# A change to a kernel

A Trainium2 kernel in raw Bass. Each change is traced through the code before it is run; then its result is given, and at the end why.

## The inputs

From the reference program:

~~~python
kernel_name = 'mk_gps_d1_gnn_r8_82fce6'
~~~

The reference program's inputs, by name, type and shape:

~~~text
x: float32 [6250, 256]
src: int32 [106250]
dst: int32 [106250]
edge_attr_16: float32 [106250, 16]
L0_gnn_W1: float32 [256, 256]
L0_gnn_att_src1: float32 [8, 32]
L0_gnn_att_dst1: float32 [8, 32]
L0_gnn_W_e1: float32 [16, 256]
L0_gnn_att_e1: float32 [8, 32]
L0_gnn_b1: float32 [256]
L0_gnn_W2: float32 [256, 256]
L0_gnn_att_src2: float32 [8, 32]
L0_gnn_att_dst2: float32 [8, 32]
L0_gnn_W_e2: float32 [16, 256]
L0_gnn_att_e2: float32 [8, 32]
L0_gnn_b2: float32 [256]
L0_mix_W_qkv: float32 [256, 768]
L0_mix_b_qkv: float32 [768]
L0_mix_W_out: float32 [256, 256]
L0_mix_b_out: float32 [256]
L0_ffn_router_w1: float32 [256, 128]
L0_ffn_router_b1: float32 [128]
L0_ffn_router_w2: float32 [128, 6]
L0_ffn_router_b2: float32 [6]
L0_ffn_expert_w1: float32 [6, 256, 256]
L0_ffn_expert_b1: float32 [6, 256]
L0_ffn_expert_w2: float32 [6, 256, 256]
L0_ffn_expert_b2: float32 [6, 256]
L0_ffn_expert_w3: float32 [6, 256, 256]
L0_ffn_expert_b3: float32 [6, 256]
~~~

## The kernel

This version passes the check below. Parts that the changes do not touch are left out, as marked.

~~~python
from contextlib import ExitStack
import numpy as np
import concourse.bass as bass
from concourse import mybir
F32 = mybir.dt.float32
BF16 = mybir.dt.bfloat16
I32 = mybir.dt.int32
U32 = mybir.dt.uint32
ALU = mybir.AluOpType
ACT = mybir.ActivationFunctionType
AX = mybir.AxisListType
P = 128
N = 6250
E = 106250
F = 256
H = 8
C = F // H
D_EDGE = 16
NEXP = 6
NB = 50
NP = NB * P
GT = P // H
NG = -(-E // (P * GT))
T = NG * GT
EP = T * P
ROW = F + 2 * H
NPC = 3 * H
TW = F + H + NPC // 2
L = 2 * T
NFIX = -(-T // P)
WIN = P + 1
# ... lines 32 to 49 left out
def build(nc, x, src_t, dst_t, dst_g, first_row, last_row, fix_t, fix_next, edge_b, W1, W2, att, we, cols, Wqkv, bqkv, Wout, rw1, rb1, rw2, rb2, ew1, eb1, ew2, eb2, ew3, eb3, out):
    with ExitStack() as top:
        def sb(name, shape, dt=F32, ctx=top):
            return ctx.enter_context(nc.sbuf_tensor(name, shape, dt))
        def pb(name, shape, ctx):
            return ctx.enter_context(nc.psum_tensor(name, shape, F32))
        def sem(name, ctx):
            return ctx.enter_context(nc.semaphore(name))
        table = [nc.dram_tensor(f"table{l}", (NP + l * NFIX * P, TW), F32).ap() for l in range(2)]
        node = nc.dram_tensor("node", (NP + NFIX * P, MW), F32).ap()
# ... lines 60 to 63 left out
        base = nc.dram_tensor("base", (NP, F), F32).ap()
        ident = sb("ident", [P, P])
        acc = sb("acc", [P, 2, NP])
# ... lines 67 to 70 left out
        parts = sb("parts", [P, T, 2, 2])
        src_sb = sb("src_sb", [P, T + GT], I32)
        rel = sb("rel", [P, T])
        islast = sb("islast", [P, T])
        first_sb = sb("first_sb", [1, T], I32)
        row_iota = sb("row_iota", [P, P])
# ... lines 77 to 95 left out
        colw = sb("colw", [P, NB, 2])
# ... lines 97 to 99 left out
        first(nc, sb, pb, sem, locals())
        for layer in range(2):
            edges(nc, sb, pb, sem, locals())
            if layer == 0:
                join(nc, sb, pb, sem, locals())
# ... lines 105 to 107 left out
        last_join(nc, sb, pb, sem, locals())
# ... lines 109 to 113 left out
        dispatch(nc, sb, pb, sem, locals())
        experts(nc, sb, pb, sem, locals())
def pieces_of(eng, row, high, rest):
    exact, parts = row[..., F + H:ROW], row[..., F + H:TW].bitcast(BF16)
# ... lines 118 to 125 left out
def first(nc, sb, pb, sem, v):
    ident, wext, wedge, gbias, cst = v["ident"], v["wext"], v["wedge"], v["gbias"], v["cst"]
    begins, ends_sep, ends_same = v["begins"], v["ends_sep"], v["ends_same"]
    src_sb, rel, islast = v["src_sb"], v["rel"], v["islast"]
    row_iota, hsel, wkq, bkq, vw, vwi = (v[k] for k in ("row_iota", "hsel", "wkq", "bkq", "vw", "vwi"))
    mvs, rstd, negm, colw, bvwk = v["mvs"], v["rstd"], v["negm"], v["colw"], v["bvwk"]
    x, table, turned_x, marks, rel_rows = v["x"], v["table"][0], v["turned_x"], v["marks"], v["rel_rows"]
    NGQ = NG // 4
    with ExitStack() as ctx:
        def tmp(name, shape, dt=F32):
            return sb("t_" + name, shape, dt, ctx)
# ... lines 137 to 151 left out
        cols = tmp("cols", [P, 8])
# ... lines 153 to 239 left out
        def _(pool):
            nc.gpsimd.iota(pcol[:], pattern=[[0, 1]], base=0, channel_multiplier=1).then_inc(s["iota"], 1)
            nc.gpsimd.iota(irow[:], pattern=[[1, P]], base=0, channel_multiplier=0).then_inc(s["iota"], 1)
            nc.gpsimd.iota(ihead[:].rearrange("p a (h c) -> p a h c", c=C), pattern=[[4, 2], [1, 4], [0, C]],
                           base=0, channel_multiplier=0).then_inc(s["iota"], 1)
            nc.gpsimd.iota(inode[:], pattern=[[P, NB]], base=0, channel_multiplier=1).then_inc(s["iota"], 1)
# ... lines 246 to 248 left out
            nc.gpsimd.memset(ones[:], 1.0).then_inc(s["iota"], 1)
            pool.wait_ge(s["iota"], 5)
# ... lines 251 to 262 left out
        def _(vec):
            def numbers():
                vec.wait_ge(s["iota"], 5)
# ... lines 266 to 290 left out
            def distances():
# ... lines 292 to 306 left out
                nc.vector.tensor_tensor(rel[:], dst_sb[:], first_b[:], ALU.subtract).then_inc(s["rel"], 1)
# ... lines 308 to 412 left out
        def _(act):
            act.dma_start(wext[:, :, 0, 0:F], v["W1"].rearrange("(a p) f -> p a f", p=P)).then_inc(s["w"], 16)
            act.dma_start(att1[:], v["att"][0:2].unsqueeze(0).broadcast_to((P, 2, F))).then_inc(s["w"], 16)
# ... lines 416 to 426 left out
            def rows(n):
# ... lines 428 to 430 left out
                for b in range(2):
                    op = nc.scalar.activation(row[:, n % RR, b, 0:ROW], ps_row[n % 2][b][:, 0:ROW], ACT.Copy)
# ... lines 433 to 446 left out
        def _(pe):
# ... lines 448 to 467 left out
            def distances():
                pe.wait_ge(s["rel"], 1)
                for b in range(NFIX):
                    m = min(P, T - b * P)
                    last = nc.tensor.transpose(late[b // 4][0:m, b % 4 * P:b % 4 * P + P], rel[:, b * P:b * P + m], ident[:])
# ... lines 473 to 481 left out
            def products():
# ... lines 483 to 489 left out
                for a in range(2):
                    for b in range(2):
                        last = nc.tensor.matmul(late[0][:, F + a:F + a + 1], wo[:, b, a * P:a * P + P], cols[:, 6 + b:7 + b],
# ... lines 493 to 505 left out
def edges(nc, sb, pb, sem, v):
    layer = v["layer"]
    ident, acc, ends = v["ident"], v["acc"], v["ends"]
    x, marks, turned_x, squares, base_rows = v["x"], v["marks"], v["turned_x"], v["squares"], v["base"]
    wkq, bkq, vw, vwi, kvw, bvwk = (v[k] for k in ("wkq", "bkq", "vw", "vwi", "kvw", "bvwk"))
    rstd, negm, colw, kx, ksums, qs = (v[k] for k in ("rstd", "negm", "colw", "kx", "ksums", "qs"))
# ... lines 512 to 518 stand in the diff
        idx = tmp("idx", [P, 2, GT], I32)
        rows = [tmp(f"rows{q}", [P, GT, TW]) for q in range(2)]
# ... lines 521 to 527 stand in the diff
        xT = tmp("xT", [P, 2, 2, P])
        xr = tmp("xr", [P, 2, F])
        if layer == 0:
            xc = tmp("xc", [P, F])
            kq = tmp("kq", [P, 2 * F])
            k2 = tmp("k2", [P, F])
            q2 = tmp("q2", [P, 2, F])
            q4 = tmp("q4", [P, F])
            k2r = tmp("k2r", [P, F])
            k4 = tmp("k4", [P, F])
            k2s = tmp("k2s", [P, 1])
            kcols = tmp("kcols", [P, NB, 4])
            inv = tmp("inv", [P, 2])
        else:
            q2 = tmp("q2", [P, 2, F])
# ... lines 543 to 551 left out
        less = tmp("less", [P, P])
        tot = tmp("tot", [P, P])
        prob = tmp("prob", [P, P])
        msg = tmp("msg", [P, RM, F])
        ps_al = pb(f"e{layer}_ps_al", [P, 512], ctx)
# ... lines 557 to 564 stand in the diff
                 "mark0", "mark1", "x0", "x1", "xT0", "xT1")
        if layer == 0:
            names += ("kq", "kqc", "xc", "k2", "q2", "inv", "k2r", "kx", "cols", "qo0", "qo1")
        else:
            names += ("q20", "q21", "q2T", "q2c", "mix", "base", "bo0", "bo1", "kxs", "kxT", "kxc", "kv", "kvw")
        s = {n: sem(f"e{layer}_{n}", ctx) for n in names}
        s_on = sem(f"e{layer}_on", ctx)
# ... lines 572 to 574 left out
        def _(sp):
            def fetch(g, q, i):
                sp.wait_ge(s["scores"], g + 1)
                sp.dma_start(relb[:, q], v["rel_rows"][bass.ds(g * GT, GT), :].unsqueeze(0).broadcast_to((P, GT, P))
                             ).then_inc(s[f"rel{q}"], 16)
                sp.dma_start(eattr[:, q], v["edge_b"][:, bass.ds(g * 2, 2), :]).then_inc(s[f"eattr{q}"], 16)
            def fetch_marks(g, q):
                if not isinstance(g, int) or g >= 2:
                    sp.wait_ge(s["prob"], g - 1)
                sp.dma_start(mark[:, q], marks[bass.ds(g, 1)].rearrange("a k h e -> (a k h) e").rearrange("p (m e) -> p m e", m=2)
                             ).then_inc(s[f"mark{q}"], 16)
            def step(g, q, i):
                fetch(g, q, i)
                if not isinstance(g, int) or g >= 1:
                    fetch_marks(g - 1, 1 - q)
            for g in range(4):
                step(g, g % 2, g // 2)
                if g == 0:
                    sp.dma_start(dst_score[:], table[0:NP, F + H:TW].rearrange("(b p) f -> p b f", p=P)).then_inc(s["pieces"], 16)
            for i in range(2, NG // 2):
                for q in range(2):
                    step(2 * i + q, q, i)
            fetch_marks(NG - 1, 1)
        @block.gpsimd
        def _(pool):
            pool.sem_inc(s_on, 1)
            def gather(g, q):
                pool.wait_ge(s["idx"], g + 1)
                for k in range(GT):
                    pool.wait_ge(s["msg"], 16 * g + k + 1)
                    nc.gpsimd.indirect_dma_start(
                        out=rows[q][:, k, :], out_offset=None, in_=table[0:NP],
                        in_offset=bass.IndirectOffsetOnAxis(ap=idx[:, q, k:k + 1], axis=0)).then_inc(s[f"rows{q}"], 16)
            for i in range(0, NG // 2):
                for q in range(2):
# ... lines 610 to 622 stand in the diff
                    if g > 0:
                        vec.wait_ge(s["part"], 3 * g)
                elif r == 1:
                    vec.wait_ge(s["scores"], g + 2)
                else:
                    vec.wait_ge(s["part"], 3 * g + r - 1)
                for far, number in enumerate((v["pcolf"], v["pfar"])):
                    op = nc.vector.tensor_scalar(hotT[:, r % 2, far], relb[:, q, 4 * r:4 * r + 4, :], number[:, 0:1], None,
                                                 ALU.is_equal)
                op.then_inc(s["hotT"], 1)
# ... lines 633 to 641 stand in the diff
                nc.vector.tensor_copy(idx[:, q, :], src_sb[:, bass.ds(g * GT, GT)]).then_inc(s["idx"], 1)
            def leaky(g, q, i, more=True):
                vec.wait_ge(s[f"rows{q}"], 256 * i + 256)
                if more:
                    indices(g + 2, q)
                vec.wait_ge(s["scores"], g + 3)
# ... lines 648 to 659 left out
            def less_highest(g, q):
# ... lines 661 to 663 left out
                nc.vector.tensor_copy(ends[:, bass.ds(g, 1), :, 0:1].rearrange("p a b c -> p (a b c)"), seg[:, 0:P:P - 1])
            def running(g, q):
                vec.wait_ge(s["ex"], g + 2)
                nc.vector.tensor_tensor_scan(run[q], mark[:, q, 1, 0:P], ex[q],
                                             0.0, ALU.mult, ALU.add)
                vec.drain()
            def whole(g, q):
                nc.vector.tensor_tensor_scan(tot[:, ::-1], mark[:, q, 0, 1:P + 1][:, ::-1], run[q][:, ::-1], -BIG, ALU.add, ALU.max)
                vec.drain()
                nc.vector.tensor_copy(ends[:, bass.ds(g, 1), :, 1:2].rearrange("p a b c -> p (a b c)"), tot[:, 0:P:P - 1])
                nc.vector.tensor_single_scalar(run[q], tot[:], 1e-16, ALU.add)
                vec.drain()
            def inverse(q):
                nc.vector.reciprocal(seg[:], run[q])
                vec.drain()
            def probability(g, q):
                if not isinstance(g, int) or g > 0:
                    vec.wait_ge(s["probT"], g)
# ... lines 682 to 687 stand in the diff
                nc.vector.tensor_single_scalar(k2s[:], k2s[:], EPS_DIV, ALU.add)
                vec.drain()
                nc.vector.reciprocal(inv[:, 0:1], k2s[:])
                vec.drain()
                nc.vector.tensor_tensor(inv[:, 1:2], inv[:, 0:1], rstd[:, bass.ds(g, 1)], ALU.mult).then_inc(s["inv"], 1)
            def keys_sums():
                vec.wait_ge(s["cols"], NB + 1)
                nc.vector.tensor_reduce(ksums[:, 0:4], kcols[:].rearrange("p g c -> p c g"), AX.X, ALU.add)
            def mixed(g, q, i):
                vec.wait_ge(s["mix"], g + 1)
                vec.wait_ge(s[f"x{q}"], 16 * i + 16)
                if not isinstance(g, int) or g >= 2:
                    vec.wait_ge(s[f"bo{q}"], 16 * i)
                nc.vector.tensor_tensor(base[:, q], ps_b[:, 0:F], xr[:, q], ALU.add)
                vec.drain()
                nc.vector.scalar_tensor_tensor(base[:, q], ps_b[:, F:2 * F], qs[:, 3, bass.ds(g, 1)], base[:, q],
                                               ALU.mult, ALU.add).then_inc(s["base"], 1)
# ... lines 705 to 721 left out
                                                        ALU.mult, ALU.add)
                op.then_inc(s["kvw"], 1)
            def step(g, q, i, softmax=True, ahead=True):
                n, p = g + 1, 1 - q
                block_too = not isinstance(g, int) or g < NB
# ... lines 727 to 742 stand in the diff
                        highest(n, p, i if p == 1 else i + 1)
                    if softmax and k == 8:
                        less_highest(n, p)
                    if softmax and k == 10:
                        running(n, p)
                    if softmax and k == 11:
                        whole(n, p)
                    if softmax and k == 12:
                        inverse(p)
# ... lines 752 to 759 stand in the diff
            if layer == 0:
# ... lines 761 to 768 stand in the diff
            less_highest(0, 0)
            running(0, 0)
            whole(0, 0)
            inverse(0)
            probability(0, 0)
            for r in range(4):
                turned_hots(1, 1, r, 0)
            if layer == 1:
                key_values()
            for i in range(0, NG // 2 - 1):
                step(2 * i, 0, i)
                step(2 * i + 1, 1, i)
            step(NG - 2, 0, NG // 2 - 1, ahead=False)
            step(NG - 1, 1, NG // 2 - 1, softmax=False, ahead=False)
            if layer == 0:
                keys_sums()
        @block.scalar
        def _(act):
            first = [act.alloc_register(f"e{layer}_act{k}") for k in range(GT)]
# ... lines 788 to 799 stand in the diff
                    if layer == 0:
                        act.wait_ge(s["xc"], g)
                act.dma_start(xT[:, q], turned_x[bass.ds(i, 1), :, :, q * P:q * P + P].rearrange("a p b n -> (a p) b n")
                             ).then_inc(s[f"xT{q}"], 16)
                act.dma_start(xr[:, q], x[bass.ds(g * P, P), :]).then_inc(s[f"x{q}"], 16)
                if layer == 1:
                    act.dma_start(q2[:, q], squares[bass.ds(g * P, P), :]).then_inc(s[f"q2{q}"], 16)
            def store_block(g, q):
                if layer == 0:
                    act.wait_ge(s["q2"], g + 1)
                    act.dma_start(squares[bass.ds(g * P, P), :], q2[:, q]).then_inc(s[f"qo{q}"], 16)
                else:
                    act.wait_ge(s["base"], g + 2)
                    act.dma_start(base_rows[bass.ds(g * P, P), :], base[:, q]).then_inc(s[f"bo{q}"], 16)
            def rows_centred(g, q, i):
                act.wait_ge(s[f"x{q}"], 16 * i + 16)
                act.wait_ge(s["kx"], g + 1)
# ... lines 817 to 823 stand in the diff
                nc.scalar.activation(k2[:], kq[:, F:2 * F], ACT.Square, accum_out=k2s[:]).then_inc(s["k2"], 1)
                if not isinstance(g, int) or g >= 2:
                    act.wait_ge(s[f"qo{q}"], 16 * i)
                nc.scalar.activation(q2[:, q], kq[:, 0:F], ACT.Square, accum_out=qs[:, 0, bass.ds(g, 1)]).then_inc(s["q2"], 1)
                act.wait_ge(s["q2"], g + 1)
                nc.scalar.activation(q4[:], q2[:, q], ACT.Square, accum_out=qs[:, 1, bass.ds(g, 1)])
            def keys_scaled(g):
                act.wait_ge(s["inv"], g + 1)
                nc.scalar.activation(k2r[:], k2[:], ACT.Copy, scale=inv[:, 1:2])
                nc.scalar.activation(k4[:], k2[:], ACT.Square, scale=inv[:, 0:1]).then_inc(s["k2r"], 1)
            def squares_turned(g):
                act.wait_ge(s["q2T"], g + 1)
                nc.scalar.activation(q2T[:], ps_a[:, 0:2 * P].rearrange("p (a n) -> p a n", a=2), ACT.Copy).then_inc(s["q2c"], 1)
            def step(g, q, i, softmax=True):
                act.reg_load(first, first_sb[0:1, bass.ds(g * GT, GT)])
# ... lines 839 to 866 stand in the diff
            fetch_block(0, 0, 0)
            if layer == 1:
                act.wait_ge(s["kxT"], 1)
                nc.scalar.activation(kxT[:], ps_a[:].rearrange("p (b c) -> p b c", b=2), ACT.Copy).then_inc(s["kxc"], 1)
            exps(0, 0)
            step(0, 0, 0)
            step(1, 1, 0)
            for i in range(1, NG // 2 - 2):
                step(2 * i, 0, i)
# ... lines 876 to 885 stand in the diff
        def _(pe):
            at_block = [pe.alloc_register(f"e{layer}_pe{k}") for k in range(GT)]
            def scores(g, q, r, i):
                if r == 0:
                    if not isinstance(g, int) or g > 0:
                        pe.wait_ge(s["less"], g)
                    pe.wait_ge(s["pieces"], 16)
                    pe.wait_ge(s[f"eattr{q}"], 16 * i + 16)
                    for a in range(2):
                        nc.tensor.matmul(parts_al[:, H * a:H * a + H, 0:H], eattr[:, q, a, :],
                                         wedge[:, layer], start=(a == 0), stop=False,
                                         skip_group_check=True)
                    pe.reg_load(at_block, v["block_sb"][0:1, bass.ds(g * GT, GT)])
                pe.wait_ge(s["hotT"], 4 * g + r + 1)
                for k in range(4):
                    m = 4 * r + k
                    b = pe.snap(at_block[m], min_val=0, max_val=N // P)
                    for far in range(2):
                        op = nc.tensor.matmul(parts_al[:, m, :], hotT[:, r % 2, far, k, :],
                                              pieces[:, bass.ds(b + far, 1), :].rearrange("p a c -> p (a c)"), start=False,
                                              stop=(r == 3 and k == 3 and far == 1), skip_group_check=True)
                op.then_inc(s["scores" if r == 3 else "part"], 1)
            def turn_alpha(g):
                pe.wait_ge(s["leaky"], g + 1)
                nc.tensor.transpose(turned_al, lr[:], ident[:]).then_inc(s["turned"], 1)
# ... lines 911 to 938 stand in the diff
            def turn_squares(g, q, i):
                pe.wait_ge(s[f"q2{q}"], 16 * i + 16)
                pe.wait_ge(s["q2c"], g + 1)
                for a in range(2):
                    op = nc.tensor.transpose(ps_a[:, a * P:a * P + P], q2[:, q, a * P:a * P + P], ident[:])
                op.then_inc(s["q2T"], 1)
            def mix(g, q, i):
# ... lines 946 to 948 left out
                for a in range(2):
                    nc.tensor.matmul(ps_b[:, 0:F], xT[:, q, a, :], vwi[:, a, :], start=(a == 0), stop=(a == 1),
                                     skip_group_check=True)
                for a in range(2):
                    op = nc.tensor.matmul(ps_b[:, F:2 * F], q2T[:, a, :], kvw[:, a, :], start=(a == 0), stop=(a == 1),
                                          skip_group_check=True)
                op.then_inc(s["mix"], 1)
            def step(g, q, i, softmax=True, ahead=True):
# ... lines 957 to 982 stand in the diff
                pe.wait_ge(s["xc"], 1)
                for a in range(2):
                    op = nc.tensor.matmul(ps_b[:, a * F:a * F + F], ident[:], xc[:], start=(a == 0), stop=False, skip_group_check=True)
                op.then_inc(s["kx"], 1)
            else:
                pe.sem_inc(s["q2c"], 1)
                pe.sem_inc(s["base"], 1)
                pe.wait_ge(s["kxs"], 1)
                for b in range(2):
                    for a in range(2):
                        op = nc.tensor.transpose(ps_a[:, b * F + a * P:b * F + a * P + P], kxs[:, a, b * P:b * P + P], ident[:])
# ... lines 994 to 996 left out
            if layer == 1:
# ... lines 998 to 1005 left out
            if layer == 1:
                pe.wait_ge(s["kvw"], 1)
            step(0, 0, 0)
            step(1, 1, 0)
            for i in range(1, NG // 2 - 1):
                step(2 * i, 0, i)
                step(2 * i + 1, 1, i)
            step(NG - 2, 0, NG // 2 - 1, ahead=False)
            step(NG - 1, 1, NG // 2 - 1, softmax=False, ahead=False)
def join(nc, sb, pb, sem, v):
    acc, ends, parts = v["acc"], v["ends"], v["parts"]
# ... lines 1017 to 1020 left out
    with ExitStack() as ctx:
        def tmp(name, shape, dt=F32):
            return sb(f"j_{name}", shape, dt, ctx)
# ... lines 1024 to 1027 left out
        ex, weight = fwd, mx
# ... lines 1029 to 1031 left out
        total = tmp("total", [P, 2, T])
# ... lines 1033 to 1040 left out
        ps = [pb(f"j_{q}", [P, 512], ctx) for q in range(4)]
        ps_row = [[pb(f"j_row{q}{k}", [P, 512], ctx) for k in range(2)] for q in range(2)]
        names = ("pick", "picked", "less", "ex", "weight", "inv", "spread", "taken", "total", "hT", "row", "rowc",
# ... lines 1044 to 1049 left out
        def _(sp):
            def store(n, q):
                sp.wait_ge(s["split"], n + 1)
                sp.dma_start(result[bass.ds(n * CH, CH), 0:TW].rearrange("(b p) f -> p b f", p=P), row[:, q]
# ... lines 1054 to 1059 left out
        def _(pool):
# ... lines 1061 to 1069 left out
            nc.gpsimd.tensor_tensor(ksums[:, 4:6], ksums[:, 2:4], cst[:, 1:2].broadcast_to((P, 2)), ALU.pow)
# ... lines 1071 to 1081 left out
        def _(pe):
# ... lines 1083 to 1102 left out
            pe.sem_inc(s["row"], 2)
# ... lines 1104 to 1110 left out
            def spreads(half):
                for f in range(4):
                    pe.wait_ge(s["taken" if half else "picked"], f + 1 if half else f + 5)
# ... lines 1114 to 1121 left out
            for half in range(2):
                for f in range(2):
                    pe.wait_ge(s["taken"], 4 + 2 * half + f + 1)
# ... lines 1125 to 1127 left out
            for f in range(NFIX):
# ... lines 1129 to 1131 left out
                slot, k = divmod(f % 4, 2)
# ... lines 1133 to 1140 left out
        def _(act):
# ... lines 1142 to 1166 left out
            act.sem_inc(s["on"], 1)
            act.sem_inc(s["rowc"], 2)
# ... lines 1169 to 1174 left out
            nc.scalar.activation(ex[:], top[:], ACT.Exp).then_inc(s["ex"], 1)
# ... lines 1176 to 1178 left out
            for h in range(2):
                act.wait_ge(s["total"], h + 1)
                op = nc.scalar.activation(fixT[:, h, :], total[:, h, :], ACT.Relu, bias=gbias[:, 0, h:h + 1])
            op.then_inc(s["fixT"], 1)
            for f in range(NFIX):
                n = min(P, T - f * P)
                slot, k = divmod(f % 4, 2)
                act.wait_ge(s["fix"], f + 1)
                nc.scalar.activation(fix[0:n, f, 0:ROW], ps_row[slot][k][0:n, 0:ROW], ACT.Copy).then_inc(s["fixc"], 1)
        @block.vector
        def _(vec):
# ... lines 1190 to 1196 left out
            vec.wait_ge(s["ex"], 1)
# ... lines 1198 to 1206 left out
            for half in range(2):
                for f in range(4):
                    vec.wait_ge(s["spread"], 4 * half + f + 1)
                    nc.vector.tensor_tensor(
                        a[:, f * Q:f * Q + Q].rearrange("p (t e) -> p t e", e=2),
                        ps[f][:, 0:Q].rearrange("p (t e) -> p t e", e=2),
                        parts[:, f * Q // 2:f * Q // 2 + Q // 2, half, :], ALU.mult).then_inc(s["taken"], 1)
# ... lines 1214 to 1216 left out
            for half in range(2):
# ... lines 1218 to 1221 left out
                op.then_inc(s["total"], 1)
# ... lines 1223 to 1227 left out
def last_join(nc, sb, pb, sem, v):
    acc, ends, parts, fix, node, base = v["acc"], v["ends"], v["parts"], v["fix"], v["node"], v["base"]
    ident, hsel, gbias, row_iota, cst, logits = v["ident"], v["hsel"], v["gbias"], v["row_iota"], v["cst"], v["logits"]
# ... lines 1231 to 1240 left out
    with ExitStack() as ctx:
        def tmp(name, shape, dt=F32):
            return sb(f"l_{name}", shape, dt, ctx)
# ... lines 1244 to 1247 left out
        ex, weight, inv = fwd, mx, sm[:, 0:T]
        a = tmp("a", [P, L])
        b = tmp("b", [P, 2, L])
        total = a[:].rearrange("p (h t) -> p h t", h=2)
# ... lines 1252 to 1260 left out
        at = tmp("at", [P, 3, NFIX])
# ... lines 1262 to 1270 left out
        ps = [pb(f"l_{q}", [P, 512], ctx) for q in range(4)]
# ... lines 1272 to 1313 left out
        def _(pool):
# ... lines 1315 to 1328 left out
            for m in range(NS):
# ... lines 1330 to 1336 left out
                nc.gpsimd.tensor_tensor(rows[:, :, 0:F], rows[:, :, 0:F], rows[:, :, F:2 * F], ALU.add).then_inc(s["sum"], 1)
# ... lines 1338 to 1341 left out
        def _(pe):
# ... lines 1343 to 1351 left out
            def spread(j):
                if j < 4:
                    pe.wait_ge(s["picked"], 8)
                else:
                    pe.wait_ge(s["taken"], j - 3)
# ... lines 1357 to 1401 left out
            def logit(m):
# ... lines 1403 to 1405 left out
                if kind == "fix":
                    pe.wait_ge(s["total"], 1)
                for k in range(blocks):
                    at = (2 * c + k) * NEXP
                    op = nc.tensor.matmul((ps_l if kind == "row" else ps[1])[0:n, at:at + NEXP], rhT[:, m % 2, k * P:k * P + n], rw2[:], start=True, stop=True,
                                          skip_group_check=True)
                op.then_inc(s["lg"], 1)
            def replace():
                pe.wait_ge(s["scaled"], 1)
                pe.wait_ge(s["total"], 1)
# ... lines 1416 to 1440 left out
        def _(act):
# ... lines 1442 to 1444 left out
            act.dma_start(rb2[:], v["rb2"].rearrange("(a f) -> a f", a=1).broadcast_to((P, NEXP))).then_inc(s["small"], 16)
# ... lines 1446 to 1460 left out
            def rows(m):
# ... lines 1462 to 1466 left out
                nc.scalar.activation(place(m)[:, :, 0:F], ps_row[0:n, 0:blocks * F].rearrange("p (k f) -> p k f", k=blocks),
                                     ACT.Copy).then_inc(s["rowc"], 1)
# ... lines 1469 to 1487 left out
            for m in range(NS + 4):
# ... lines 1489 to 1492 left out
                if m == 0:
                    act.wait_ge(s["less"], 1)
                    nc.scalar.activation(ex[:], top[:], ACT.Exp).then_inc(s["ex"], 1)
                if m == AT - 2:
                    act.wait_ge(s["total"], 1)
# ... lines 1498 to 1507 left out
        def _(vec):
# ... lines 1509 to 1529 left out
            def weights():
                vec.wait_ge(s["picked"], 8)
                vec.wait_ge(s["ex"], 1)
# ... lines 1533 to 1543 left out
            def products(half):
                for f in range(4):
                    j = 4 * half + f
                    vec.wait_ge(s["spread"], j + 1)
                    nc.vector.tensor_tensor(
                        a[:, f * Q:f * Q + Q].rearrange("p (t e) -> p t e", e=2),
                        ps[j % 4][:, 0:Q].rearrange("p (t e) -> p t e", e=2),
                        parts[:, f * Q // 2:f * Q // 2 + Q // 2, half, :], ALU.mult).then_inc(s["taken"], 1)
# ... lines 1552 to 1555 left out
            def whole():
                for j in range(8, 12):
# ... lines 1558 to 1561 left out
                    op.then_inc(s["taken"], 1)
                vec.wait_ge(s["taken"], 12)
                vec.sem_inc(s["total"], 1)
# ... lines 1565 to 1575 left out
            def moments(m):
                n, blocks = lanes(m)
                vec.wait_ge(s["sum"], m + 1)
# ... lines 1579 to 1630 left out
def dispatch(nc, sb, pb, sem, v):
    row_iota, logits, node, fix, fix_put = v["row_iota"], v["logits"], v["node"], v["fix"], v["fix_put"]
    who, owner = v["who"], v["owner"]
    RING = 3
    NQ = -(-NR // 4)
    with ExitStack() as ctx:
        def tmp(name, shape, dt=F32):
            return sb("d_" + name, shape, dt, ctx)
# ... lines 1639 to 1664 left out
        iota = tmp("iota", [P, P], BF16)
# ... lines 1666 to 1677 left out
        s_iota, s_less, s_ex, s_gap, s_e, s_sel, s_ps, s_hot, s_scaled, s_used, s_who, s_weight, s_stored, s_in, s_put = (
            sem("d_" + n, ctx) for n in ("iota", "less", "ex", "gap", "e", "sel", "ps", "hot", "scaled", "used", "who",
# ... lines 1680 to 1693 left out
        def _(pool):
            nc.gpsimd.iota(pcol[:], pattern=[[0, 1]], base=0, channel_multiplier=1).then_inc(s_iota, 1)
            nc.gpsimd.iota(nodei[:], pattern=[[P, NB]], base=1, channel_multiplier=1).then_inc(s_iota, 1)
            nc.gpsimd.iota(it[:], pattern=[[TH, 2], [1, TH]], base=0, channel_multiplier=0).then_inc(s_iota, 1)
# ... lines 1698 to 1743 left out
        def _(vec):
# ... lines 1745 to 1843 left out
            for c in range(NQ):
                n, q, at = of_chunk(c), c % RING, 4 * c
# ... lines 1846 to 1851 left out
                nc.vector.tensor_tensor(
                    lane[:, q, 0:2 * n, :], iota[:].unsqueeze(1).broadcast_to((P, 2 * n, P)),
                    halff[:, 0, at:at + n, :].rearrange("p b j -> p (b j)").unsqueeze(2).broadcast_to((P, 2 * n, P)),
                    ALU.is_equal).then_inc(s_hot, 1)
# ... lines 1856 to 1874 left out
def experts(nc, sb, pb, sem, v):
# ... lines 1876 to 1880 left out
    with ExitStack() as ctx:
        def tmp(name, shape, dt=F32):
            return sb("x_" + name, shape, dt, ctx)
# ... lines 1884 to 1946 left out
        def _(act):
            regs = [act.alloc_register(f"x_act{k}") for k in range(RY)]
            act.sem_inc(s["ytc"], 2)
            act.sem_inc(s["h1c"], 2)
# ... lines 1951 to 1969 left out
        def _(vec):
            regs = [vec.alloc_register(f"x_vec{k}") for k in range(RY + 3)]
            def weights(k, e):
                nc.vector.tensor_copy(w[:, k % 2].rearrange("p m a f -> p m (a f)"),
                                      ew[:, 0:2, bass.ds(e, 1)].rearrange("p m e a f -> p m (e a f)")).then_inc(s["w"], 1)
# ... lines 1975 to 2007 left out
            vec.sem_inc(s["h2c"], 2)
            vec.sem_inc(s["oc"], 2)
# ... lines 2010 to 2016 left out
        def _(pe):
# ... lines 2018 to 2063 left out
            pe.sem_inc(s["h1"], 2)
            pe.sem_inc(s["h2"], 2)
            pe.sem_inc(s["o"], 1)
# ... lines 2067 to 2108 left out
~~~

## The check

Each version is built for the chip and then run in the instruction-level simulator with its race detector on. The run must end, and the outputs must be finite and agree with the reference within bounds. A version can fail by a data race, a semaphore race, a deadlock, NaN or inf, wrong values, a read of memory that it has not written, or a refusal by the build. The simulator fills memory that was never written with NaN and refuses most reads of bytes that still belong to an earlier tile.

## Change 1, to the kernel above

~~~diff
--- before.py
+++ after.py
@@ -512,7 +512,8 @@
     parts, src_sb, rel, islast = v["parts"], v["src_sb"], v["rel"], v["islast"]
     first_sb, row_iota, wedge = v["first_sb"], v["row_iota"], v["wedge"]
     table = v["table"][layer]
-    RM = 8
+    RM = 14
+    RH = 5
     with ExitStack() as ctx:
         def tmp(name, shape, dt=F32):
             return sb(f"e{layer}_{name}", shape, dt, ctx)
@@ -521,7 +522,7 @@
         dst_score = tmp("dst_score", [P, NB, NPC // 2])
         pieces = dst_score[:].bitcast(BF16)
         eattr = tmp("eattr", [P, 2, 2, P])
-        hot = tmp("hot", [P, 2, GT, WIN])
+        hot = tmp("hot", [P, RH, 4, P])
         hotT = tmp("hotT", [P, 2, 2, 4, P], BF16)
         relb = tmp("relb", [P, 2, GT, P], BF16)
         mark = tmp("mark", [P, 2, 2, WIN], BF16)
@@ -557,8 +558,9 @@
         ps_pr = [pb(f"e{layer}_ps_pr{q}", [P, 512], ctx) for q in range(2)]
         parts_al = ps_al[:, 0:NPC * GT].rearrange("p (k x) -> p k x", k=GT)
         turned_al = ps_al[:, NPC * GT:NPC * GT + P]
-        run, ex, iota = ([ps[:, P * c:P * c + P] for ps in ps_pr] for c in (0, 1, 3))
-        ps_sum = [pb(f"e{layer}_ps_sum{q}", [P, 2, F], ctx) for q in range(3)]
+        run, ex = ([ps[:, P * c:P * c + P] for ps in ps_pr] for c in (0, 1))
+        ps_cols, iota = ps_pr[0][:, 3 * P:3 * P + 4], ps_pr[1][:, 3 * P:4 * P]
+        ps_sum = [pb(f"e{layer}_ps_sum{q}", [P, 2, 2, P], ctx) for q in range(3)]
         ps_a, ps_b = (pb(f"e{layer}_ps_{n}", [P, 512], ctx) for n in "ab")
         names = ("idx", "rows0", "rows1", "pieces", "eattr0", "eattr1", "rel0", "rel1", "hotT", "part",
                  "scores", "leaky", "turned", "less", "ex", "prob", "probT", "msg", "sum", "window", "taken",
@@ -610,13 +612,13 @@
                     gather(2 * i + q, q)
         @block.vector
         def _(vec):
-            def one_hots(g, q, r, c):
-                if g > 1:
-                    vec.wait_ge(s["sum"], 16 * g + 4 * r - 12)
-                if r == 3:
-                    nc.vector.tensor_copy(hot[:, q, :, P:P + 1], islast[:, bass.ds(g * GT, GT)].unsqueeze(2))
-                nc.vector.tensor_tensor(hot[:, q, 4 * r:4 * r + 4, 0:P], iota[c].unsqueeze(1).broadcast_to((P, 4, P)),
-                                        rel[:, bass.ds(g * GT + 4 * r, 4)].unsqueeze(2).broadcast_to((P, 4, P)), ALU.is_equal)
+            def one_hots(g, r):
+                slot = (4 * g + r) % RH
+                if 4 * g + r >= RH:
+                    vec.wait_ge(s["sum"], 8 * g + 2 * r)
+                nc.vector.tensor_copy(hot[:, slot, :, P - 1:P], islast[:, bass.ds(g * GT + 4 * r, 4)].unsqueeze(2))
+                nc.vector.tensor_tensor(hot[:, slot, :, 0:P - 1], iota[:, 0:P - 1].unsqueeze(1).broadcast_to((P, 4, P - 1)),
+                                        rel[:, bass.ds(g * GT + 4 * r, 4)].unsqueeze(2).broadcast_to((P, 4, P - 1)), ALU.is_equal)
             def turned_hots(g, q, r, i):
                 if r == 0:
                     vec.wait_ge(s[f"rel{q}"], 16 * i + 16)
@@ -633,9 +635,10 @@
             def message(g, q, k):
                 if k == 0:
                     vec.wait_ge(s["probT"], g + 1)
-                vec.wait_ge(s["sum"], 16 * g + 16 + k - RM + 1)
+                if k % 2 == 0:
+                    vec.wait_ge(s["sum"], 8 * g + k // 2 + 9 - RM // 2)
                 nc.vector.tensor_tensor(
-                    msg[:, k % RM, :].rearrange("p (h c) -> p h c", c=C),
+                    msg[:, (16 * g + k) % RM, :].rearrange("p (h c) -> p h c", c=C),
                     rows[q][:, k, 0:F].rearrange("p (h c) -> p h c", c=C),
                     ps_pr[q][:, H * k:H * k + H].unsqueeze(2).broadcast_to((P, H, C)), ALU.mult).then_inc(s["msg"], 1)
             def indices(g, q):
@@ -682,6 +685,8 @@
                 nc.vector.tensor_tensor(prob[:], ex[q], seg[:], ALU.mult).then_inc(s["prob"], 1)
             def keys_centred(g):
                 vec.wait_ge(s["kq"], g + 1)
+                if g > 0:
+                    vec.wait_ge(s["q2"], g)
                 nc.vector.tensor_tensor(kq[:], ps_a[:], bkq[:], ALU.add).then_inc(s["kqc"], 1)
             def keys_scales(g):
                 vec.wait_ge(s["k2"], g + 1)
@@ -727,16 +732,18 @@
                 for k in range(GT):
                     message(g, q, k)
                     if block_too and layer == 0:
-                        if k == 10:
+                        if k == 13:
                             keys_centred(g)
-                        if k == 15:
-                            keys_scales(g)
-                    if block_too and layer == 1 and k == 15:
-                        mixed(g, q, i)
-                    if softmax and k in (1, 5, 9, 14):
-                        one_hots(n, p, {1: 0, 5: 1, 9: 2, 14: 3}[k], q)
-                    if ahead and k in (3, 6, 13, 15):
-                        turned_hots(g + 2, q, {3: 0, 6: 1, 13: 2, 15: 3}[k], i + 1)
+                    if layer == 0 and k == 11 and 0 < g <= NB:
+                        keys_scales(g - 1)
+                    if layer == 1 and k == 2 and 0 < g <= NB:
+                        mixed(g - 1, p, (g - 1) // 2)
+                    if k in (1, 5, 9):
+                        one_hots(g, {1: 1, 5: 2, 9: 3}[k])
+                    if softmax and k == 13:
+                        one_hots(n, 0)
+                    if ahead and k in (3, 6, 14, 15):
+                        turned_hots(g + 2, q, {3: 0, 6: 1, 14: 2, 15: 3}[k], i + 1)
                     if softmax and k == 4:
                         leaky(n, p, i if p == 1 else i + 1, more=ahead)
                     if softmax and k == 7:
@@ -752,8 +759,7 @@
                         probability(n, p)
             vec.sem_inc(s["msg"], 32)
             vec.wait_ge(s_on, 1)
-            for c in range(2):
-                nc.vector.tensor_copy(iota[c], row_iota[:])
+            nc.vector.tensor_copy(iota, row_iota[:])
             vec.drain()
             indices(0, 0)
             indices(1, 1)
@@ -761,8 +767,8 @@
                 nc.vector.memset(xc[:], 0.0).then_inc(s["xc"], 1)
             else:
                 scales()
+            one_hots(0, 0)
             for r in range(4):
-                one_hots(0, 0, r, 1)
                 turned_hots(0, 0, r, 0)
             leaky(0, 0, 0)
             highest(0, 0, 0)
@@ -788,12 +794,15 @@
             def exps(g, q):
                 act.wait_ge(s["less"], g + 1)
                 nc.scalar.activation(ex[q], less[:], ACT.Exp).then_inc(s["ex"], 1)
-            def window(g, q, k, at):
-                act.wait_ge(s["window"], 16 * g + k + 1)
-                act.wait_ge(s["sum"], 16 * g + 16 + k + 1)
-                nc.scalar.activation(acc[:, :, bass.ds(at[k], P)], ps_sum[(k + q) % 3][:, :, 0:P], ACT.Copy).then_inc(s["window"], 1)
-                nc.scalar.activation(parts[:, bass.ds(g * GT + k, 1)].rearrange("p t a b -> p (t a) b"),
-                                     ps_sum[(k + q) % 3][:, :, 0:P + 1:P], ACT.Copy).then_inc(s["taken"], 1)
+            def windows(g, k, at):
+                pair = 8 * g + k // 2
+                act.wait_ge(s["sum"], pair + 9)
+                for e in range(2):
+                    act.wait_ge(s["window"], 16 * g + k + e + 1)
+                    nc.scalar.activation(acc[:, :, bass.ds(at[k + e], P)], ps_sum[pair % 3][:, e], ACT.Copy).then_inc(s["window"], 1)
+                nc.scalar.activation(parts[:, bass.ds(g * GT + k, 2)].rearrange("p t a b -> p (t a) b"),
+                                     ps_sum[pair % 3][:].rearrange("p t a n -> p (t a) n")[:, :, 0:P:P - 1], ACT.Copy
+                                     ).then_inc(s["taken"], 1)
             def fetch_block(g, q, i):
                 if not isinstance(g, int) or g >= 2:
                     act.wait_ge(s["kq" if layer == 0 else "base"], g - 1 if layer == 0 else g)
@@ -817,7 +826,7 @@
                 nc.scalar.activation(xc[:], xr[:, q], ACT.Identity, bias=negm[:, bass.ds(g, 1)]).then_inc(s["xc"], 1)
             def columns(g):
                 act.wait_ge(s["kx"], g + 2)
-                nc.scalar.activation(kcols[:, bass.ds(g, 1), :].rearrange("p a b -> p (a b)"), ps_a[:, 0:4], ACT.Copy
+                nc.scalar.activation(kcols[:, bass.ds(g, 1), :].rearrange("p a b -> p (a b)"), ps_cols, ACT.Copy
                                      ).then_inc(s["cols"], 1)
             def block_squares(g, q, i):
                 act.wait_ge(s["kqc"], g + 1)
@@ -839,28 +848,28 @@
                 at = [act.snap(first[k], min_val=0, max_val=N) for k in range(GT)]
                 block_too = not isinstance(g, int) or g < NB
                 for k in range(GT):
-                    window(g, q, k, at)
-                    if layer == 0 and (not isinstance(g, int) or 0 < g <= NB):
-                        if k == 1:
+                    if k % 2 == 0:
+                        windows(g, k, at)
+                    if layer == 0:
+                        if k == 1 and 0 < g <= NB:
+                            block_squares(g - 1, 1 - q, (g - 1) // 2)
+                        if k == 5 and 0 < g <= NB:
+                            store_block(g - 1, 1 - q)
+                        if k == 7 and 1 < g <= NB + 1:
+                            columns(g - 2)
+                        if k == 9 and 0 < g <= NB:
+                            rows_centred(g - 1, 1 - q, (g - 1) // 2)
+                        if k == 13 and 0 < g <= NB:
                             keys_scaled(g - 1)
-                        if k == 5:
-                            columns(g - 1)
-                    if block_too and layer == 0:
-                        if k == 8:
-                            rows_centred(g, q, i)
-                        if k == 11:
-                            block_squares(g, q, i)
-                    if block_too and layer == 1 and k == 4:
-                        squares_turned(g)
-                    if block_too and k == 6:
-                        if not isinstance(g, int) or g + 1 < NB:
-                            fetch_block(g + 1, 1 - q, i + q)
-                    if layer == 0 and k == 3 and (not isinstance(g, int) or 0 < g <= NB):
-                        store_block(g - 1, 1 - q)
-                    if softmax and k == 5:
+                    else:
+                        if k == 4 and block_too:
+                            squares_turned(g)
+                        if k == 5 and 0 < g <= NB:
+                            store_block(g - 1, 1 - q)
+                    if k == 10 and g + 1 < NB:
+                        fetch_block(g + 1, 1 - q, i + q)
+                    if softmax and k == 3:
                         exps(g + 1, 1 - q)
-                    if k == 3 and layer == 1 and (not isinstance(g, int) or 0 < g <= NB):
-                        store_block(g - 1, 1 - q)
             act.sem_inc(s["window"], 1)
             act.sem_inc(s["taken"], 3)
             act.sem_inc(s["ex"], 1)
@@ -876,10 +885,10 @@
                 step(2 * i + 1, 1, i)
             for g in range(NG - 4, NG - 1):
                 step(g, g % 2, g // 2)
+            step(NG - 1, 1, NG // 2 - 1, softmax=False)
             if layer == 0:
                 act.wait_ge(s["kx"], NB + 1)
                 nc.scalar.activation(kx[:], ps_b[:].rearrange("p (a f) -> p a f", a=2), ACT.Copy)
-            step(NG - 1, 1, NG // 2 - 1, softmax=False)
             for q in range(2):
                 act.wait_ge(s[("qo" if layer == 0 else "bo") + str(q)], 16 * NB // 2)
         @block.tensor
@@ -911,28 +920,33 @@
             def turn_prob(g, q):
                 pe.wait_ge(s["prob"], g + 1)
                 nc.tensor.transpose(ps_pr[q][:, 0:P], prob[:], ident[:]).then_inc(s["probT"], 1)
-            def total(g, q, k):
-                pe.wait_ge(s["msg"], 16 * g + 32 + k + 1)
-                pe.wait_ge(s["taken"], 16 * g + k + (2 if q == 0 and k < 2 else 1))
-                for a in range(2):
-                    op = nc.tensor.matmul(ps_sum[(k + q) % 3][:, a, 0:WIN], msg[:, k % RM, a * P:a * P + P], hot[:, q, k, :],
-                                          start=(a == 0), stop=True, skip_group_check=True)
+            def totals(g, k):
+                pair = 8 * g + k // 2
+                pe.wait_ge(s["msg"], 16 * g + 32 + k + 2)
+                pe.wait_ge(s["taken"], pair + 1)
+                for e in range(2):
+                    for a in range(2):
+                        op = nc.tensor.matmul(ps_sum[pair % 3][:, e, a], msg[:, (16 * g + k + e) % RM, a * P:a * P + P],
+                                              hot[:, (4 * g + k // 4) % RH, (k + e) % 4], start=(e == 0 and a == 0), stop=True,
+                                              skip_group_check=True)
                 op.then_inc(s["sum"], 1)
             def keys(g, q, i):
                 pe.wait_ge(s[f"xT{q}"], 16 * i + 16)
-                pe.wait_ge(s["cols"], g + 1)
+                if g > 0:
+                    pe.wait_ge(s["kqc"], g)
                 for a in range(2):
                     op = nc.tensor.matmul(ps_a[:], xT[:, q, a, :], wkq[:, a, :], start=(a == 0), stop=(a == 1))
                 op.then_inc(s["kq"], 1)
             def key_sums(g):
                 pe.wait_ge(s["xc"], g + 2)
                 pe.wait_ge(s["k2r"], g + 1)
+                pe.wait_ge(s["cols"], g + 1)
                 for a in range(2):
                     nc.tensor.matmul(ps_b[:, a * F:a * F + F], k2r[:, a * P:a * P + P], xc[:], start=False, stop=False,
                                      skip_group_check=True)
-                    nc.tensor.matmul(ps_a[:, a:a + 1], k2r[:, a * P:a * P + P], colw[:, bass.ds(g, 1), 0:1].rearrange("p a b -> p (a b)"),
+                    nc.tensor.matmul(ps_cols[:, a:a + 1], k2r[:, a * P:a * P + P], colw[:, bass.ds(g, 1), 0:1].rearrange("p a b -> p (a b)"),
                                      start=(a == 0), stop=True, skip_group_check=True)
-                    op = nc.tensor.matmul(ps_a[:, 2 + a:3 + a], k4[:, a * P:a * P + P],
+                    op = nc.tensor.matmul(ps_cols[:, 2 + a:3 + a], k4[:, a * P:a * P + P],
                                           colw[:, bass.ds(g, 1), 1:2].rearrange("p a b -> p (a b)"),
                                           start=False, stop=True, skip_group_check=True)
                 op.then_inc(s["kx"], 1)
@@ -957,26 +971,28 @@
                 n, p, m, j = g + 1, 1 - q, g + 2, i + 1
                 block_too = not isinstance(g, int) or g < NB
                 for k in range(GT):
-                    total(g, q, k)
-                    if layer == 0 and k == 4 and (not isinstance(g, int) or 0 < g <= NB):
-                        key_sums(g - 1)
-                    if block_too and layer == 0 and k == 8:
-                        keys(g, q, i)
-                    if block_too and layer == 1:
+                    if k % 2 == 1:
+                        totals(g, k - 1)
+                    if layer == 0:
+                        if k == 3 and 1 < g <= NB + 1:
+                            key_sums(g - 2)
+                        if k == 7 and block_too:
+                            keys(g, q, i)
+                    elif block_too:
                         if k == 0:
                             turn_squares(g, q, i)
-                        if k == 8:
+                        if k == 11:
                             mix(g, q, i)
                     if softmax and k == 4:
                         turn_alpha(n)
                     if softmax and k == 12:
                         turn_prob(n, p)
-                    if ahead and k in (9, 10, 13, 15):
-                        scores(m, q, {9: 0, 10: 1, 13: 2, 15: 3}[k], j)
+                    if ahead and k in (9, 10, 14, 15):
+                        scores(m, q, {9: 0, 10: 1, 14: 2, 15: 3}[k], j)
             def ahead_of_all(g, rounds):
                 for r in range(rounds):
                     scores(g, g, r, 0)
-            pe.sem_inc(s["sum"], 16)
+            pe.sem_inc(s["sum"], 8)
             pe.sem_inc(s["scores"], 2)
             if layer == 0:
                 pe.sem_inc(s["cols"], 1)
~~~

### Trace

1. The diff, hunk by hunk.
- RM goes from 8 to 14, and RH = 5 is new.
- `hot` becomes [P,5,4,128]: 10240 bytes against 16512. `msg` grows by 6144 bytes.
- `iota` lives only in bank `ps_pr[1]`, columns 384:512. `ps_cols` is new, in bank `ps_pr[0]`, columns 384:388. `ps_sum` becomes [P,2,2,128], still one bank each.
- `one_hots` puts `islast` in column 127 and waits on `sum` in pairs.
- `message` uses ring 14. `keys_centred` gains a `q2` wait.
- The Vector step schedule moves `keys_centred`, `keys_scales`, `mixed`, `one_hots` and `turned_hots`.
- ScalarE `windows` works in pairs, `columns` reads `ps_cols`, and the ScalarE schedule moves.
- TensorE `totals` works in pairs, `keys` waits on `kqc`, and `key_sums` writes `ps_cols` and lags two blocks. The initial `sum` is 8.

2. Space. SBUF change is 6144 - 6272 = -128 bytes. PSUM is ps_al 1, ps_pr 2, ps_sum 3, ps_a and ps_b 2, so 8 banks. It fits.

3. The `msg` ring. Message m = 16g+k reuses the slot of m-14, which pair 8g+k/2-7 reads. `sum` starts at 8, so that pair is done at 8g+k/2+2. The wait is 8g+k/2+9-7, the same number. For g=0, k=14 it is 9, which is pair 0. `totals` waits on `msg` 16g+32+k+2, the increment of message k+1 after the initial 32. Exact.

4. The `hot` ring. Round R = 4g+r replaces R-5, read by pairs 2R-10 and 2R-9, done at sum = 2R = 8g+2r. The code waits for exactly that. Round (g,1) is issued at k=1, before message 5 on the same queue, and `totals(g,4)` waits for message 5. Rounds 2 and 3 come at k=5 and 9, before messages 9 and 13. Round (n,0) at k=13 precedes the next step. Producers come first.

5. `ps_sum`. `taken` starts at 3 and pair p waits for p+1, so pair p-3 has been read. `windows` waits sum >= pair+9, which is pair p finished. Within a bank, start is set only at e=0, a=0; the other three matmuls find cleared bits and overwrite disjoint columns. The slice 0:128:127 gives columns 0 and 127, so both operands are [P,4,2].

6. Does losing column 127 as a node column give wrong values? A tile would need a node 127 past its first among 128 sorted edges. E = 106250 over 6250 nodes averages 17 edges per node, so first rows step by about 8 per tile. The `islast` sum lands in acc column at+127 and the next window, starting slightly later, overwrites it. The last window lies near node 6250, so that column falls in the padding below 6400. No visible harm.

7. Layer 0 block chain, at step g. ScalarE `block_squares(g-1)` at k=1 needs kqc >= g, made in step g-1. Vector `keys_scales(g-1)` at k=11 needs k2 >= g. `keys_centred(g)` at k=13 waits q2 >= g, so `kq` has been read. TensorE `key_sums(g-2)` at k=3 needs xc >= g, k2r >= g-1 and cols >= g-1, all from step g-1. `rows_centred(g-1)` at k=9 needs kx >= g, given by that `key_sums`. `keys_scaled(g-1)` follows it, so `k2r` is free. The last is `key_sums(49)` at g=51, giving kx = 51 = NB+1, and `columns(49)` gives cols = 51. The final step now precedes the wait for kx. The chain ends without a cycle.

8. Layer 1. `mixed(g-1)` at k=2 makes base = g+1. `mix(g)` at k=11, `store_block(g-1)` and `fetch_block(g+1)` can then go on. `turned_hots` at k=14 and 15 need part 3m+1 and 3m+2, from scores at k=9 and 10. It runs through.

9. Bank `ps_pr[1]`. Before, `one_hots(n, p, ..., q)` read `iota[q]`, the bank opposite to the one that `exps(n, 1-q)` writes. Now every round reads `iota` in `ps_pr[1]`. Take g=2, q=0, p=1. `less_highest(3,1)` runs on Vector at k=8. ScalarE, waiting in `exps(3, 1)` at `act.wait_ge(s["less"], g + 1)`, then writes `ex[1]`, columns 128:256 of `ps_pr[1]`. Vector waits for `ex` only in `running` at k=10. In between, at k=9, stands `one_hots(2, 3)`, whose `tensor_tensor` reads `iota` in `ps_pr[1]`. Its only wait is sum >= 8·2+6 = 22, pairs of the step before. Is anything else between the two? Message 9 has an odd k and no wait. ScalarE write and Vector read of one bank on all quadrants stand unordered. The Trainium skill's PSUM page calls this a collision even when the columns differ.

10. Bank `ps_pr[0]`. Take g=2 again. TensorE `key_sums(0)` at k=3 runs after `totals(2,2)`, which needs message 3. Its matmuls write `ps_cols` in `ps_pr[0]`. Vector messages 4, 5 and on read `ps_pr[0][:, 8k:8k+8]` at q=0. Message 4 waits sum >= 8·2+2+2 = 20, which is met before `totals(2,2)`, and message 5 waits for nothing. No semaphore keeps `key_sums` apart from messages 4 to 7. ScalarE `columns(0)` at k=7 reads the same bank beside later messages. The old code had these four columns in `ps_a`, away from Vector's message reads. The Trainium skill (PSUM page) says guarding must go by bank and quadrant, not by address.

11. Does the start flag in `ps_pr[0]` also damage data? It clears bits only, and the transposed probabilities are complete data. No wrong value from that.

12. Weighing. Rings, counts, shapes and the end of the run all close. Two places remain where engines touch one PSUM bank unordered: `iota` against `exps` on even g, and `ps_cols` against the messages on even g from 2. Both recur through the edge loop, the second only in layer 0, with accesses released close together. The forecast is a PSUM bank conflict, reported as a data race; the doubt is only how strictly disjoint columns in a bank are judged.

Verdict before the run: it fails with a data race (chance of passing: 21 in 100).

### Result

The version failed with a data race.

~~~text
PsumBankConflict: PSUM bank conflict (core 0): Activation WRITE(e0_ps_pr1) and the earlier DVE READ(e0_ps_pr1) both use PSUM bank 2, partitions 0-31, and nothing orders them: the earlier instruction is DVE instruction #315 and engine Activation is only synchronized with DVE instructions through #311.
Prior Instruction I-5316 : DVE TensorTensor out=[dt.float32@e0_hot_set+1536:[[2560, 128], [128, 4], [1, 127]]] in=[dt.float32@e0_ps_pr1_set+384:[[512, 128], [0, 4], [1, 127]], dt.float32@rel_set+12:[[832, 128], [1, 4], [0, 127]]] op=AluOpType.is_equal 
Current Instruction I-9888 : ACT Activation wait:S[e0_less]>=2 out=[dt.float32@e0_ps_pr1_set+128:[[512, 128], [1, 128]]] in=[dt.float32@e0_less_set:[[128, 128], [1, 128]], 0, 1, 0] func=ActivationFunctionType.Exp  update:S[e0_ex]++1
~~~

## Trying a fix

Step 9 found this fault. DVE #315 is `one_hots(0, 3)` (slot 3, `rel` column 12) reading `iota` in `e0_ps_pr1`; Activation's Exp, which waits `less` >= 2, is `exps(1, 1)`, ordered only through #311. `turn_prob` meets the k=13 round likewise; step 10's `ps_cols` slip is mended too.

~~~diff
--- before.py
+++ after.py
@@ -560,7 +560,8 @@
         turned_al = ps_al[:, NPC * GT:NPC * GT + P]
         run, ex = ([ps[:, P * c:P * c + P] for ps in ps_pr] for c in (0, 1))
-        ps_cols, iota = ps_pr[0][:, 3 * P:3 * P + 4], ps_pr[1][:, 3 * P:4 * P]
+        iota = row_iota
         ps_sum = [pb(f"e{layer}_ps_sum{q}", [P, 2, 2, P], ctx) for q in range(3)]
         ps_a, ps_b = (pb(f"e{layer}_ps_{n}", [P, 512], ctx) for n in "ab")
+        ps_cols = ps_a[:, 0:4]
         names = ("idx", "rows0", "rows1", "pieces", "eattr0", "eattr1", "rel0", "rel1", "hotT", "part",
                  "scores", "leaky", "turned", "less", "ex", "prob", "probT", "msg", "sum", "window", "taken",
@@ -760,5 +761,4 @@
             vec.sem_inc(s["msg"], 32)
             vec.wait_ge(s_on, 1)
-            nc.vector.tensor_copy(iota, row_iota[:])
             vec.drain()
             indices(0, 0)
@@ -935,4 +935,5 @@
                 if g > 0:
                     pe.wait_ge(s["kqc"], g)
+                    pe.wait_ge(s["cols"], g)
                 for a in range(2):
                     op = nc.tensor.matmul(ps_a[:], xT[:, q, a, :], wkq[:, a, :], start=(a == 0), stop=(a == 1))
~~~

`one_hots` then reads SBUF only. `ps_cols` returns to `ps_a`: `key_sums(g-2)` follows message 3 of step g, hence `keys_centred(g-1)`, and `keys(g)` waits cols >= g, which `columns(g-2)` supplies. That wait closes no cycle: ScalarE at k=7 needs `totals(g, 6)`, issued before `keys`, and Vector only through k=8. No space is added. The main risk is another fault hidden behind the first, perhaps in layer 1, where left-out waits govern `mix`. Chance of passing: 82 in 100.

The patched version passed the check.

The pass confirms that the patched version runs with `row_iota` in SBUF and `ps_cols` in `ps_a`; it was not run on a chip. It cures the fault: `one_hots` no longer touches PSUM. It gives up the change's separate place for the four columns, so `keys(g)` again waits on `cols`, now for `columns(g - 2)` where before the change it waited for `columns(g - 1)`. No run tested the `ps_cols` hunk alone, so it is not proven needed.

## Why change 1 failed

The deciding rule is per bank and quadrant, not per address. The message applies it, and the Trainium skill's PSUM page says that ScalarE and VectorE at disjoint columns of one bank and quadrant collide. Before the change, step g read `iota[q]` while `exps` wrote bank 1 - q, and the four columns lay in `ps_a`, guarded by the `cols` wait in `keys`.

On a chip, an overlap in time would raise `PSUM_COLLISION` and could spoil the read (not run).

The trace in hindsight. The forecast was right, by the right cause. Step 9 decided it; its example is g = 2, while the run stopped at g = 0, where `one_hots(0, 3)` has no `sum` wait.

Step 12 is false in "Two places remain". A third is `one_hots(n, 0)` at k = 13 on even g: `probability` at k = 12 has by then freed TensorE's `turn_prob(n, 1)` to write the bank that it reads (not run). The patched version reads `row_iota` in SBUF there. A fourth is `columns(g - 2)` on odd g from 3: it reads `ps_pr[0]` with nothing to order it against Vector's `running(n, 0)`, which works in the same bank (not run).

The `ps_cols` fault of step 10 was not reached by the run; the patched version moves those columns back to `ps_a`. The result settles step 12's doubt: disjoint columns do conflict. Step 6 rests on contents of `islast` and the row tables that are not printed.

To carry over. When an operand is moved to another PSUM bank, or copies of a constant in several banks are merged into one, check for every access to it which other engine may be reading or writing the same bank and quadrant at that moment, even in other columns, and which wait orders the two.
